# A change to a kernel

A Trainium2 kernel in Tile for eight cores. Each change is traced through the code before it is run; then its result is given, and at the end why.

## The reference

~~~python
import numpy as np
import jax
import jax.numpy as jnp
def _softmax(x, axis=-1):
    return jax.nn.softmax(x, axis=axis)
def _gelu(x):
    return jax.nn.gelu(x, approximate=True)
def _silu(x):
    return jax.nn.silu(x)
def _sigmoid(x):
    return jax.nn.sigmoid(x)
def _layernorm(x, axis=-1, eps=1e-05):
    m = jnp.mean(x, axis=axis, keepdims=True)
    v = jnp.var(x, axis=axis, keepdims=True)
    return (x - m) / jnp.sqrt(v + eps)
def _scatter_add(tgt, idx, src, axis=0):
    return tgt.at[idx].add(src)
def _segment_sum(src, seg, n):
    return jax.ops.segment_sum(src, seg, n)
kernel_name = 'mk_cond_resid_d2_seqx_r2_c152d2'
def setup_float32(seed: int=0):
    np.random.seed(seed)
    _w = jnp.asarray
    def _rec_inputs():
        import jax
        import jax.numpy as jnp
        _rk = jax.random.key(0)
        x = 8.748e-05 + 1 * jax.random.normal(jax.random.fold_in(_rk, 1), (4, 1024, 1024), jnp.float32)
        _lenS = 1024 - jax.random.randint(jax.random.fold_in(_rk, 7), (4,), 0, max(1, 1024 // 4) + 1, jnp.int32)
        _lenS2 = 1024 - jax.random.randint(jax.random.fold_in(_rk, 8), (4,), 0, max(1, 1024 // 4) + 1, jnp.int32)
        fside_BxSx1_0 = -0.00499425 + 1.0058 * jax.random.normal(jax.random.fold_in(_rk, 11), (4, 1024, 1), jnp.float32)
        cond_2048 = 0.00513981 + 1.0024 * jax.random.normal(jax.random.fold_in(_rk, 12), (4, 1024), jnp.float32)
        return (x, fside_BxSx1_0, cond_2048)
    x, fside_BxSx1_0, cond_2048 = _rec_inputs()
    def _L0_cond_setup():
        import jax, jax.numpy as jnp
        import numpy as np
        G, N, K = (16, 1024, 10240)
        key = jax.random.key(0)
        k1, k2, k3 = jax.random.split(key, 3)
        return {'emb_s': jax.random.normal(k1, (G, N, 1), dtype=jnp.float32), 'emb_t': jax.random.normal(k2, (G, 1, N), dtype=jnp.float32), 'attention_weights': jax.random.normal(k3, (G, N, N), dtype=jnp.float32), 'k': K}
    _L0_cond_all = _L0_cond_setup()
    _L0_cond_in = {k: v for k, v in _L0_cond_all.items() if k in ()}
    del _L0_cond_all
    def _L1_cond_setup():
        import jax, jax.numpy as jnp
        import numpy as np
        HEADS = 16
        EPS = 1e-06
        def _rms_norm(x, g):
            xf = x.astype(jnp.float32)
            y = xf * jax.lax.rsqrt(jnp.mean(xf * xf, axis=-1, keepdims=True) + EPS)
            return y.astype(x.dtype) * g
        key = jax.random.key(0)
        ks = jax.random.split(key, 6)
        b, n, dim, emb_dim = (4, 1024, 1024, 1024)
        d_head = dim // HEADS
        return {'x': jax.random.normal(ks[0], (b, n, dim), jnp.float32), 'emb': jax.random.normal(ks[1], (b, 1, emb_dim), jnp.float32), 'W_emb': jax.random.normal(ks[2], (emb_dim, 2 * dim), jnp.float32) * emb_dim ** (-0.5), 'b_emb': jnp.zeros((2 * dim,), jnp.float32), 'g_norm': jnp.ones((dim,), jnp.float32), 'W_qkv': jax.random.normal(ks[3], (dim, 3 * dim), jnp.float32) * dim ** (-0.5), 'g_q': jnp.ones((d_head,), jnp.float32), 'g_k': jnp.ones((d_head,), jnp.float32), 'W_out': jax.random.normal(ks[4], (dim, dim), jnp.float32) * dim ** (-0.5)}
    _L1_cond_all = _L1_cond_setup()
    _L1_cond_in = {k: v for k, v in _L1_cond_all.items() if k in ('W_emb', 'b_emb', 'g_norm', 'W_qkv', 'g_q', 'g_k', 'W_out')}
    del _L1_cond_all
    return {'x': x, 'fside_BxSx1_0': fside_BxSx1_0, 'cond_2048': cond_2048, 'L1_cond_W_emb': _L1_cond_in['W_emb'], 'L1_cond_b_emb': _L1_cond_in['b_emb'], 'L1_cond_g_norm': _L1_cond_in['g_norm'], 'L1_cond_W_qkv': _L1_cond_in['W_qkv'], 'L1_cond_g_q': _L1_cond_in['g_q'], 'L1_cond_g_k': _L1_cond_in['g_k'], 'L1_cond_W_out': _L1_cond_in['W_out']}
def reference_float32(x, fside_BxSx1_0, cond_2048, L1_cond_W_emb, L1_cond_b_emb, L1_cond_g_norm, L1_cond_W_qkv, L1_cond_g_q, L1_cond_g_k, L1_cond_W_out):
    import jax
    import jax.numpy as jnp
    def _L0_cond_ref(emb_s, emb_t, attention_weights, k):
        import jax, jax.numpy as jnp
        import numpy as np
        G, N, K = (16, 1024, 10240)
        g, n = (emb_s.shape[0], emb_s.shape[1])
        adj = emb_s * emb_t
        att = jax.nn.softmax(attention_weights, axis=-1) * (1.0 / np.sqrt(n).astype(np.float32))
        adj = adj * att
        diag = jnp.arange(n)
        adj = adj.at[:, diag, diag].set(-jnp.inf)
        flat = adj.reshape(g, n * n)
        _, idx = jax.lax.top_k(flat, k)
        rows = jnp.arange(g)[:, None]
        out = jnp.zeros((g, n * n), dtype=adj.dtype).at[rows, idx].set(1.0)
        return out.reshape(g, n, n)
    def _L1_cond_ref(x, emb, W_emb, b_emb, g_norm, W_qkv, g_q, g_k, W_out):
        import jax, jax.numpy as jnp
        import numpy as np
        HEADS = 16
        EPS = 1e-06
        def _rms_norm(x, g):
            xf = x.astype(jnp.float32)
            y = xf * jax.lax.rsqrt(jnp.mean(xf * xf, axis=-1, keepdims=True) + EPS)
            return y.astype(x.dtype) * g
        b, n, dim = x.shape
        h = HEADS
        d = dim // h
        scale_shift = emb @ W_emb + b_emb
        scale, shift = jnp.split(scale_shift, 2, axis=-1)
        xn = _rms_norm(x, g_norm) * (1.0 + scale) + shift
        qkv = xn @ W_qkv
        qkv = qkv.reshape(b, n, 3, h, d)
        q, k, v = jnp.moveaxis(qkv, 2, 0)
        q = jnp.swapaxes(q, 1, 2)
        k = jnp.swapaxes(k, 1, 2)
        v = jnp.swapaxes(v, 1, 2)
        q = _rms_norm(q, g_q)
        k = _rms_norm(k, g_k)
        logits = jnp.einsum('bhqd,bhkd->bhqk', q, k) * d ** (-0.5)
        attn = jax.nn.softmax(logits, axis=-1)
        o = jnp.einsum('bhqk,bhkd->bhqd', attn, v)
        o = jnp.swapaxes(o, 1, 2).reshape(b, n, dim)
        return o + o @ W_out
    x = x + _L0_cond_ref(fside_BxSx1_0, cond_2048[:, None, :], x, 10240)
    x = x + _L1_cond_ref(x, cond_2048[:, None, :], L1_cond_W_emb, L1_cond_b_emb, L1_cond_g_norm, L1_cond_W_qkv, L1_cond_g_q, L1_cond_g_k, L1_cond_W_out)
    return x
_drawn_inputs = setup_float32
def setup_float32(seed=0):
    import zlib
    import numpy as np
    out = dict(_drawn_inputs(seed))
    spreads = {'L1_cond_b_emb': (0.0, 0.1),
     'L1_cond_g_norm': (1.0, 0.6),
     'L1_cond_g_q': (1.0, 0.6),
     'L1_cond_g_k': (1.0, 0.6)}
    factors = {}
    for name, (base, spread) in spreads.items():
        noise = np.random.default_rng([zlib.crc32(name.encode()), seed]).standard_normal(out[name].shape)
        drawn = base * np.exp(spread * noise) if base else spread * noise
        out[name] = jnp.asarray(drawn.astype(out[name].dtype))
    for name, factor in factors.items():
        out[name] = (out[name] * factor).astype(out[name].dtype)
    return out
def setup_inputs():
    return {k: jnp.asarray(v).astype(jnp.bfloat16) for k, v in setup_float32(0).items()}
def reference(**inputs):
    out = reference_float32(**{k: v.astype(jnp.float32) for k, v in inputs.items()})
    return jax.tree.map(lambda v: v.astype(jnp.bfloat16), out)
~~~

## The kernel

This version passes the check below.

~~~python
import numpy as np
import concourse.bass as bass
import concourse.tile as tile
from concourse import mybir
from concourse.libnrt import (
    PhysicalAddress,
    get_dma_mask_from_physical,
    logical_to_physical_core_id,
)
from concourse.masks import make_identity
F32 = mybir.dt.float32
BF16 = mybir.dt.bfloat16
AF = mybir.ActivationFunctionType
ALU = mybir.AluOpType
AX = mybir.AxisListType
P = 128
K_TOP = 10240
SAMPLE_TARGET = 2340
GRID_S = [r / 2048 for r in (0.5, 0.75, 0.92, 1.06, 1.2, 1.7)]
GRID_E = [0.82, 0.89, 0.92, 0.945, 0.97, 1.0]
NF = 4
SUM_MIN, SUM_MAX = 1e-30, 1e36
WINDOW = 27.0
PAIR = ("core_a", "core_b")
ALL = ("core_a", "core_b", "hbm")
def input_shard_spec():
    return {
        "x": (PAIR, None, None),
        "fside_BxSx1_0": (PAIR, None, None),
        "L1_cond_W_emb": (None, ALL),
        "L1_cond_b_emb": (ALL,),
    }
def _peer(arm, rank):
    lg = arm.logical - arm.logical % 8 + rank
    phys = logical_to_physical_core_id(lg, arm.pa.node_id, trn_type="TRN2")
    pa = PhysicalAddress.from_phys(phys, arm.pa.node_id)
    return pa, get_dma_mask_from_physical(arm.pa.phys, phys)
def kernel(tc, ins, outs):
    nc = tc.nc
    from contextlib import ExitStack
    with ExitStack() as es:
        _body(es, tc, nc, ins, outs[0])
def _body(es, tc, nc, ins, out):
    x, fs, cond = ins["x"], ins["fside_BxSx1_0"], ins["cond_2048"]
    w_emb, b_emb = ins["L1_cond_W_emb"], ins["L1_cond_b_emb"]
    w_qkv, w_out = ins["L1_cond_W_qkv"], ins["L1_cond_W_out"]
    g_norm, g_q, g_k = ins["L1_cond_g_norm"], ins["L1_cond_g_q"], ins["L1_cond_g_k"]
    cst = es.enter_context(tc.sbuf_pool(name="cst", bufs=1))
    wts = es.enter_context(tc.sbuf_pool(name="wts", bufs=1))
    big = es.enter_context(tc.sbuf_pool(name="big", bufs=1))
    sm = es.enter_context(tc.sbuf_pool(name="sm", bufs=4))
    al = es.enter_context(tc.sbuf_pool(name="al", bufs=1))
    wk = es.enter_context(tc.sbuf_pool(name="wk", bufs=2))
    pmm = es.enter_context(tc.psum_pool(name="pmm", bufs=2))
    pms = es.enter_context(tc.psum_pool(name="pms", bufs=1))
    pss = es.enter_context(tc.psum_pool(name="pss", bufs=2))
    pso = es.enter_context(tc.psum_pool(name="pso", bufs=1))
    dram = es.enter_context(tc.tile_pool(name="dram", bufs=1, space=bass.MemoryType.DRAM))
    pid = nc.partition_id()
    batch = pid // 2
    half = pid % 2
    nc.scalar.preload_act_table_set("natural_log_exp_and_others")
    ident = cst.tile([P, P], BF16, name="ident")
    make_identity(nc, ident[:])
    ident_f = cst.tile([P, P], F32, name="ident_f")
    make_identity(nc, ident_f[:])
    ones_f = cst.tile([P, P], F32, name="ones_f")
    nc.gpsimd.memset(ones_f[:], 1.0)
    nhalf_f = cst.tile([P, P], F32, name="nhalf_f")
    nc.gpsimd.memset(nhalf_f[:], -0.5)
    ones_b = cst.tile([P, P], BF16, name="ones_b")
    nc.gpsimd.memset(ones_b[:], 1.0)
    nhalf_b = cst.tile([P, P], BF16, name="nhalf_b")
    nc.gpsimd.memset(nhalf_b[:], -0.5)
    c128 = cst.tile([P, 4], BF16, name="c128")
    nc.gpsimd.memset(c128[:], 128.0)
    bones = cst.tile([P, P], BF16, name="bones")
    nc.gpsimd.memset(bones[:], 0.0)
    nc.gpsimd.memset(bones[0:64, 0:64], 1.0)
    nc.gpsimd.memset(bones[64:128, 64:128], 1.0)
    eps = cst.tile([P, 1], F32, name="eps")
    nc.gpsimd.memset(eps[:], 1e-6)
    neg = cst.tile([P, P], F32, name="neg")
    nc.gpsimd.memset(neg[:], -3.0e38)
    own0 = half * 512
    oth0 = 512 - half * 512
    xt = big.tile([P, 4, 1024], BF16, name="xt")
    st = cst.tile([P, 4], BF16, name="st")
    trow = cst.tile([P, 1024], BF16, name="trow")
    nc.sync.dma_start(out=xt[:, 0, :], in_=x[0, bass.ds(own0, P), :])
    nc.scalar.dma_start(out=st[:], in_=fs[0, bass.ds(own0, 512), :].rearrange("(r p) o -> p (r o)", p=P))
    for r in range(1, 4):
        nc.sync.dma_start(out=xt[:, r, :], in_=x[0, bass.ds(own0 + r * P, P), :])
    nc.scalar.dma_start(out=trow[:], in_=cond[bass.ds(batch, 1), :].to_broadcast([P, 1024]))
    n_gr = len(GRID_S) + len(GRID_E) + 1
    consts = nc.inline_tensor(np.tile(np.concatenate([np.array(GRID_S + GRID_E + [1.0], dtype=np.float32)]), (P, 1)), name="consts")
    gr = cst.tile([P, n_gr], F32, name="gr")
    nc.sync.dma_start(out=gr[:], in_=consts[:, :])
    wemb_t = al.tile([P, 8, 256], BF16, name="wemb_t", offset=40960)
    cond_t = cst.tile([4, 1024], BF16, name="cond_t")
    nc.sync.dma_start(out=cond_t[:], in_=cond[:, :])
    bemb_t = cst.tile([P, 2], BF16, name="bemb_t")
    nc.sync.dma_start(out=bemb_t[:], in_=b_emb.rearrange("(j p) -> p j", p=P))
    nc.sync.dma_start(out=wemb_t[:], in_=w_emb.rearrange("(k p) n -> p k n", p=P))
    wqkv_t = wts.tile([P, 8, 3072], BF16, name="wqkv_t")
    wv = w_qkv.rearrange("(k p) n -> p k n", p=P)
    wout_t = wts.tile([P, 8, 1024], BF16, name="wout_t")
    def load_qkv(part, after=None):
        if after is not None:
            nc.gpsimd.tensor_copy(wqkv_t[0:1, 0, part * 1024 : part * 1024 + 1], after)
        nc.sync.dma_start(out=wqkv_t[:, :, part * 1024 : part * 1024 + 1024], in_=wv[:, :, part * 1024 : part * 1024 + 1024])
    load_qkv(1)
    eye4 = nc.inline_tensor(np.eye(4, dtype=np.float32), name="eye4")
    bsel = cst.tile([P, 4], F32, name="bsel")
    nc.sync.dma_start(out=bsel[:], in_=eye4[bass.ds(batch, 1), :].to_broadcast([P, 4]))
    gn = cst.tile([P, 8], BF16, name="gn")
    nc.sync.dma_start(out=gn[:], in_=g_norm.rearrange("(k p) -> p k", p=P))
    gqk = cst.tile([P, 2], BF16, name="gqk")
    for j, g in enumerate((g_q, g_k)):
        for i in range(2):
            nc.sync.dma_start(out=gqk[64 * i : 64 * i + 64, j : j + 1], in_=g.rearrange("(p o) -> p o", o=1))
    ss_mine = cst.tile([P, 8], F32, name="ss_mine")
    ss_all = cst.tile([P, 8, 8], F32, name="ss_all")
    fl_all = cst.tile([P, 8, 1], F32, name="fl_all")
    samp = cst.tile([P, 2, 128], F32, name="samp")
    cand = cst.tile([P, 2, 132], F32, name="cand")
    k_peer = big.tile([P, 8, 512], BF16, name="k_peer")
    v_own = big.tile([P, 2, 4, 8, 65], BF16, name="v_own")
    v_peer = big.tile([P, 2, 4, 8, 65], BF16, name="v_peer")
    recv = [dram.tile([P, 7, 2, 512], BF16, name=f"recv{r}") for r in range(4)]
    recv_s = [dram.tile([P, 7, 2, 512], BF16, name=f"recv_s{r}") for r in range(4)]
    for n in range(2):
        nc.gpsimd.memset(v_own[:, n, :, :, 64:65], 1.0)
    cc = es.enter_context(
        tc.collective(
            replica_groups=[list(range(8))],
            shared_outs=[fl_all[:], ss_all[:], samp[:, 1, :], cand[:, 1, :], k_peer[:], v_peer[:]] + [t[:] for t in recv + recv_s],
            sems=20,
        )
    )
    s_ss, s_smp, s_cand = cc.sems[:3]
    s_k, s_v, s_o, s_f = cc.sems[3:11], cc.sems[11:13], cc.sems[13:19], cc.sems[19]
    def swap(dst, src, sem):
        for arm in tc.SwitchCoreId([mybir.EngineType.Pool], n=128):
            pa, mask = _peer(arm, (arm.logical % 8) ^ 1)
            cc.remote_dma(dst, src, remote_sem=sem, pid=pa.pnc, routing_id=pa.rid, dma_engine_mask=mask)
            cc.wait_inc(sem, mask.bit_count(), acquire=[dst])
    v = al.tile([P, 4, 1024], F32, name="v", offset=0)
    exs = [al.tile([P, 1024], F32, name=f"ex{i}", offset=16384 + 4096 * i) for i in range(2)]
    sqs = [al.tile([P, 1024], BF16, name=f"sq{i}", offset=40960 + 2048 * i) for i in range(2)]
    ws = [al.tile([P, 1024], F32, name=f"w{i}", offset=24576 + 4096 * i) for i in range(3)]
    ws = [ws[0], ws[0], ws[1], ws[2]]
    sgs = [wk.tile([P, 1024], BF16, name=f"sg{i}", bufs=1) for i in range(2)]
    junk_a = al.tile([P, 1024], BF16, name="junk_a", offset=36864)
    junk_v = al.tile([P, 256], F32, name="junk_v", offset=38912)
    def gate_values(xr, sr, vr, base, ex, pool_max=False):
        eng = nc.gpsimd if pool_max else nc.vector
        m1 = wk.tile([P, 512], BF16, name="m1")
        eng.tensor_max(m1[:], xr[:, 0:512], xr[:, 512:1024])
        m2 = wk.tile([P, 256], BF16, name="m2")
        eng.tensor_max(m2[:], m1[:, 0:256], m1[:, 256:512])
        nmx = sm.tile([P, 1], F32, name="nmx")
        nc.vector.tensor_reduce(nmx[:], m2[:], AX.X, ALU.max, negate=True)
        ssum = sm.tile([P, 1], F32, name="ssum")
        nc.scalar.activation(ex[:], xr, AF.Exp, bias=nmx[:], accum_out=ssum[:])
        ci = sm.tile([P, 1], F32, name="ci")
        nc.vector.reciprocal(ci[:], ssum[:])
        nc.vector.tensor_scalar(ci[:], ci[:], sr, 1.0 / 32.0, ALU.mult, ALU.mult)
        nc.vector.scalar_tensor_tensor(vr, ex[:], ci[:], trow[:], ALU.mult, ALU.mult)
        nc.vector.copy_predicated(vr[:, bass.ds(base, P)], ident_f[:].bitcast(mybir.dt.uint32), neg[:])
    for r in range(4):
        gate_values(xt[:, r, :], st[:, r : r + 1], v[:, r, :], own0 + r * P, exs[r % 2])
        for j in range(4):
            c0 = 256 * r + 64 * j
            nc.vector.max(samp[:, 0, (4 * r + j) * 8 : (4 * r + j) * 8 + 8], v[:, r, c0 : c0 + 64])
    swap(samp[:, 1, :], samp[:, 0, :], s_smp)
    et_ps = pmm.tile([P, 8, 4], BF16, tag="mm", name="et_ps")
    for k in range(8):
        nc.tensor.transpose(et_ps[:, k, :], cond_t[:, k * P : k * P + P], ident[0:4, 0:4])
    embT = cst.tile([P, 8, 4], BF16, name="embT")
    nc.vector.tensor_copy(embT[:], et_ps[:])
    ss_ps = pmm.tile([P, 2, 4], F32, tag="mm", name="ss_ps")
    for j in range(2):
        for k in range(8):
            nc.tensor.matmul(ss_ps[:, j, :], lhsT=wemb_t[:, k, j * P : j * P + P], rhs=embT[:, k, :], start=k == 0, stop=k == 7)
    for j in range(2):
        nc.vector.tensor_scalar(ss_mine[:, 4 * j : 4 * j + 4], ss_ps[:, j, :], bemb_t[:, j : j + 1], None, ALU.add)
    inc = cc.remote_dma_broadcast_einops(ss_all[:], ss_mine[:], remote_sem=s_ss, repeat="R p f -> S p R f")
    def count_grid(data, tg, n, nd):
        cnt = sm.tile([P, 8], BF16, name="cnt")
        for g in range(n):
            if g < nd:
                nc.vector.tensor_scalar(junk_v[:].rearrange("p (a b) -> p a b", a=2), data, tg[:, g : g + 1], None, ALU.is_ge, ALU.add, accum_out=cnt[:, g : g + 1])
            else:
                nc.scalar.activation(junk_a[:, 0:256].rearrange("p (a b) -> p a b", a=2), data, AF.Sign, bias=tg[:, g : g + 1], scale=-1.0, accum_out=cnt[:, g : g + 1])
        c_ps = pmm.tile([P, 8], F32, tag="mm", name="c_ps")
        nc.tensor.matmul(c_ps[:, 0:nd], lhsT=ones_b[:], rhs=cnt[:, 0:nd], start=True, stop=True)
        nc.tensor.matmul(c_ps[:, nd:n], lhsT=ones_b[:], rhs=c128[:, 0 : n - nd], start=True, stop=False)
        nc.tensor.matmul(c_ps[:, nd:n], lhsT=nhalf_b[:], rhs=cnt[:, nd:n], start=False, stop=True)
        return c_ps
    def interp(tg, off, c_ps, n, target, sub, nxt, n2):
        tgn0 = sm.tile([P, 16], F32, name="tgn0")
        nc.gpsimd.tensor_scalar(tgn0[:, 0:n2], gr[:, nxt : nxt + n2], tg[:, 0:1], None, ALU.mult)
        dt_ = sm.tile([P, 16], F32, name="dt_")
        nc.gpsimd.tensor_sub(dt_[:, 0 : n - 1], tg[:, 1:n], tg[:, 0 : n - 1])
        num = sm.tile([P, 16], F32, name="num")
        nc.vector.tensor_scalar(num[:, 0:n], c_ps[:, 0:n], target, sub, ALU.subtract, ALU.add)
        den = sm.tile([P, 16], F32, name="den")
        nc.vector.scalar_tensor_tensor(den[:, 0 : n - 1], num[:, 0 : n - 1], 0.25, num[:, 1:n], ALU.add, ALU.subtract)
        nc.vector.reciprocal(den[:, 0 : n - 1], den[:, 0 : n - 1])
        nc.vector.scalar_tensor_tensor(num[:, 0 : n - 1], num[:, 0 : n - 1], 0.0, den[:, 0 : n - 1], ALU.max, ALU.mult)
        acc = sm.tile([P, 1], F32, name="acc")
        nc.vector.scalar_tensor_tensor(den[:, 0 : n - 1], num[:, 0 : n - 1], 1.0, dt_[:, 0 : n - 1], ALU.min, ALU.mult, accum_out=acc[:])
        tgn = sm.tile([P, 16], F32, name="tgn")
        nc.vector.scalar_tensor_tensor(tgn[:, 0:n2], gr[:, nxt : nxt + n2], acc[:], tgn0[:, 0:n2], ALU.mult, ALU.add)
        return tgn
    es.enter_context(nc.allow_low_precision(reason="integers up to 256 are exact in bf16"))
    n_s, n_e = len(GRID_S), len(GRID_E)
    one_c = n_s + n_e
    sv = samp[:].rearrange("p a (s e) -> p a s e", e=8)
    sg = sm.tile([P, 1], BF16, name="sg")
    with nc.allow_low_precision(reason="only places the search grid"):
        nc.vector.tensor_reduce(sg[:], sv[:, 0, :, 0], AX.X, ALU.add)
    t0_ps = pmm.tile([P, 1], F32, tag="mm", name="t0_ps")
    nc.tensor.matmul(t0_ps[:], lhsT=ones_b[:], rhs=sg[:], start=True, stop=True)
    tgs = sm.tile([P, 8], F32, name="tgs")
    nc.vector.tensor_scalar(tgs[:, 0:n_s], gr[:, 0:n_s], t0_ps[:], None, ALU.mult)
    load_qkv(2, samp[0:1, 1, 0:1])
    tge = interp(tgs, 0, count_grid(samp[:], tgs, n_s, 4), n_s, float(SAMPLE_TARGET), 0.0, n_s, n_e)
    t_hi = tge[:, n_e - 1 : n_e]
    for r in (3, 2, 0, 1):
        sgn = sgs[r - 2] if r >= 2 else junk_a
        nc.scalar.activation(sgn[:], v[:, r, :], AF.Sign, bias=t_hi, scale=-1.0, accum_out=cand[:, 0, 128 + r : 129 + r])
        if r >= 2:
            nc.gpsimd.tensor_mul(ws[r][:], v[:, r, :], sgn[:])
    for r in (0, 1, 3, 2):
        if r < 2:
            nc.vector.scalar_tensor_tensor(ws[r][:], v[:, r, :], t_hi, v[:, r, :], ALU.is_lt, ALU.mult)
        for j in range(4):
            nc.vector.max(cand[:, 0, (4 * r + j) * 8 : (4 * r + j) * 8 + 8], ws[r][:, 256 * j : 256 * j + 256])
    swap(cand[:, 1, :], cand[:, 0, :], s_cand)
    cc.wait_inc(s_ss, inc, acquire=[ss_all[:]])
    sst = cst.tile([P, 16, 4], F32, name="sst")
    nc.vector.tensor_mul(sst[:], ss_all[:].rearrange("p r (j b) -> p (r j) b", b=4), bsel[:].unsqueeze(1).to_broadcast([P, 16, 4]))
    sst_r = cst.tile([P, 16], F32, name="sst_r")
    nc.vector.tensor_reduce(sst_r[:], sst[:], AX.X, ALU.add)
    a_t = cst.tile([P, 8], F32, name="a_t")
    b_t = cst.tile([P, 8], F32, name="b_t")
    nc.vector.scalar_tensor_tensor(a_t[:], sst_r[:, 0:8], 1.0, gn[:], ALU.add, ALU.mult)
    nc.vector.tensor_copy(b_t[:], sst_r[:, 8:16])
    gg = cst.tile([P, 1], F32, name="gg")
    nc.vector.tensor_scalar(gg[:], gqk[:, 0:1], gqk[:, 1:2], None, ALU.mult)
    nc.vector.tensor_scalar(gg[:], gg[:], 0.125, None, ALU.mult)
    sg2 = sm.tile([P, 1], F32, name="sg2")
    nc.vector.tensor_reduce(sg2[:], cand[:, :, 128:132], AX.XY, ALU.add)
    m_ps = pmm.tile([P, 1], F32, tag="mm", name="m_ps")
    nc.tensor.matmul(m_ps[:], lhsT=nhalf_f[:], rhs=sg2[:], start=True, stop=True)
    rank = sm.tile([P, 1], F32, name="rank")
    nc.vector.tensor_scalar(rank[:], m_ps[:], -1.0, float(K_TOP - 524288), ALU.mult, ALU.add)
    E = cand[:, :, 0:128]
    load_qkv(0, cand[0:1, 1, 0:1])
    nc.gpsimd.tensor_copy(wout_t[0:1, 0, 0:1], cand[0:1, 1, 0:1])
    nc.sync.dma_start(out=wout_t[:], in_=w_out.rearrange("(k p) n -> p k n", p=P))
    tg2 = interp(tge, n_s, count_grid(E, tge, n_e, 4), n_e, rank[:], float(WINDOW), one_c, 1)
    t_w = tg2[:, 0:1]
    w2 = wk.tile([P, 2, 128], F32, name="w2")
    nc.vector.scalar_tensor_tensor(w2[:], E, t_w, E, ALU.is_lt, ALU.mult)
    few = sm.tile([P, 8], F32, name="few")
    nc.vector.max(few[:], w2[:].rearrange("p a b -> p (a b)"))
    f_ps = pss.tile([P, 2, 512], F32, tag="s", name="f_ps")
    for j in range(NF):
        nc.tensor.matmul(f_ps[:, 0, j * P : j * P + P], lhsT=few[:, j : j + 1].to_broadcast([P, P]), rhs=ident_f[:], start=True, stop=True)
    fv = wk.tile([P, NF * P], F32, name="fv", bufs=1)
    nc.scalar.copy(fv[:], f_ps[:, 0, 0 : NF * P])
    cw = sm.tile([P, 1], BF16, name="cw")
    nc.vector.tensor_scalar(w2[:], E, t_w, None, ALU.is_ge, ALU.add, accum_out=cw[:])
    cw_ps = pmm.tile([P, 1], F32, tag="mm", name="cw_ps")
    nc.tensor.matmul(cw_ps[:], lhsT=ones_b[:], rhs=cw[:], start=True, stop=True)
    rk = sm.tile([P, 8], F32, name="rk")
    jv = wk.tile([P, NF * P], BF16, name="jv", bufs=1)
    for j in range(2):
        nc.vector.tensor_scalar(jv[:], fv[:], few[:, j : j + 1], None, ALU.is_ge, ALU.add, accum_out=rk[:, j : j + 1])
    for j in range(2, NF):
        nc.scalar.activation(junk_a[:, 0 : NF * P], fv[:], AF.Sign, bias=few[:, j : j + 1], scale=-1.0, accum_out=rk[:, j : j + 1])
    rank2 = sm.tile([P, 1], F32, name="rank2")
    nc.vector.tensor_sub(rank2[:], rank[:], cw_ps[:])
    nc.vector.tensor_scalar(rk[:, 2:NF], rk[:, 2:NF], -0.5, 0.5 * (NF * P + 1), ALU.mult, ALU.add)
    sel = sm.tile([P, 8], F32, name="sel")
    tsel = sm.tile([P, 1], F32, name="tsel")
    nc.vector.scalar_tensor_tensor(sel[:, 0:NF], rk[:, 0:NF], rank2[:], few[:, 0:NF], ALU.is_equal, ALU.mult, accum_out=tsel[:])
    thr_ps = pmm.tile([P, 1], F32, tag="mm", name="thr_ps")
    nc.tensor.matmul(thr_ps[:], lhsT=ones_f[:], rhs=tsel[:], start=True, stop=True)
    thr = cst.tile([P, 1], F32, name="thr")
    nc.vector.tensor_copy(thr[:], thr_ps[:])
    xp = big.tile([P, 4, 1024], BF16, name="xp")
    xnT = al.tile([P, 8, 512], BF16, name="xnT", offset=45056)
    k_own = al.tile([P, 8, 512], BF16, name="k_own", offset=0)
    qT = al.tile([P, 8, 512], BF16, name="qT", offset=8192)
    def v_part(r, n):
        ps = pmm.tile([P, 512], F32, tag="mm", name="ps")
        for k in range(8):
            nc.tensor.matmul(ps[:], lhsT=xnT[:, k, r * P : r * P + P], rhs=wqkv_t[:, k, 2048 + n * 512 : 2560 + n * 512], start=k == 0, stop=k == 7)
        nc.vector.tensor_copy(v_own[:, n, r, :, 0:64], ps[:].rearrange("p (h d) -> p h d", d=64))
    def norm_rows():
        two = [pss.tile([P, 2, 512], F32, tag="s", name="tp") for _ in range(2)]
        banks = [t[:, j, :] for t in two for j in range(2)]
        banks += [pmm.tile([P, 512], F32, tag="mm", name="tpm")[:] for _ in range(2)]
        banks += [pms.tile([P, 512], F32, tag="ms", name="tps")[:], pso.tile([P, 512], F32, tag="o", name="tpo")[:]]
        for r in range(4):
            nc.vector.scalar_tensor_tensor(xp[:, r, :], v[:, r, :], thr[:], xt[:, r, :], ALU.is_ge, ALU.add)
            if r == 0:
                for _ in range(8):
                    nc.tensor.matmul(banks[7], lhsT=ident[:], rhs=xp[:, 0, 0:512], start=True, stop=True)
            sq = sqs[r % 2]
            ms = sm.tile([P, 1], F32, name="ms")
            nc.scalar.activation(sq[:], xp[:, r, :], AF.Square, accum_out=ms[:])
            rs = sm.tile([P, 1], F32, name="rs")
            nc.scalar.activation(rs[:], ms[:], AF.Ln, bias=eps[:], scale=1.0 / 1024)
            nc.scalar.activation(rs[:], rs[:], AF.Exp, scale=-0.5)
            dg = sm.tile([P, P], BF16, name="dg")
            nc.vector.tensor_scalar(dg[:], ident[:], rs[:], None, ALU.mult)
            for k in (4, 5, 0, 1, 2, 3, 6, 7):
                nc.tensor.matmul(banks[k][:, r * P : r * P + P], lhsT=xp[:, r, k * P : k * P + P], rhs=dg[:], start=True, stop=True)
        for j, k in enumerate((4, 5, 0, 1, 2, 3, 6, 7)):
            if j % 2 == 0:
                nc.vector.tensor_scalar(xnT[:, k, :], banks[k], a_t[:, k : k + 1], b_t[:, k : k + 1], ALU.mult, ALU.add)
            else:
                nc.scalar.activation(xnT[:, k, :], banks[k], AF.Identity, bias=b_t[:, k : k + 1], scale=a_t[:, k : k + 1])
    norm_rows()
    chk = sm.tile([P, 2], BF16, name="chk")
    nc.vector.tensor_scalar(w2[:], E, thr[:], None, ALU.is_ge, ALU.add, accum_out=chk[:, 0:1])
    j16 = sm.tile([P, 2, 16], F32, name="j16")
    cv = E.rearrange("p a (s e) -> p a s e", e=8)
    nc.vector.tensor_scalar(j16[:], cv[:, :, :, 7], thr[:], None, ALU.is_ge, ALU.add, accum_out=chk[:, 1:2])
    k_ps = pmm.tile([P, 2], F32, tag="mm", name="k_ps")
    nc.tensor.matmul(k_ps[:], lhsT=ones_b[:], rhs=chk[:], start=True, stop=True)
    bad = sm.tile([P, 3], F32, name="bad")
    nc.vector.tensor_scalar(bad[:, 0:1], k_ps[:, 0:1], rank[:], None, ALU.not_equal)
    nc.vector.tensor_scalar(bad[:, 1:2], thr[:], 0.0, None, ALU.is_le)
    nc.vector.tensor_copy(bad[:, 2:3], k_ps[:, 1:2])
    badi = cst.tile([P, 1], mybir.dt.int32, name="badi")
    bads = sm.tile([P, 1], F32, name="bads")
    nc.vector.tensor_reduce(bads[:], bad[:], AX.X, ALU.add)
    nc.vector.tensor_copy(badi[:], bads[:])
    flag = nc.values_load(badi[0:1, 0:1], min_val=0, max_val=1 << 24)
    with tc.If(flag != 0):
        vp = al.tile([P, 4, 1024], F32, name="vp", offset=24576)
        sp_ = sm.tile([P, 4], BF16, name="sp_")
        nc.sync.dma_start(out=sp_[:], in_=fs[0, bass.ds(oth0, 512), :].rearrange("(r p) o -> p (r o)", p=P))
        for r in range(4):
            xq = sqs[0]
            nc.sync.dma_start(out=xq[:], in_=x[0, bass.ds(oth0 + r * P, P), :])
            gate_values(xq[:], sp_[:, r : r + 1], vp[:, r, :], oth0 + r * P, exs[0])
        mx = sm.tile([P, 2], F32, name="mx")
        nc.vector.tensor_reduce(mx[:, 0:1], trow[:], AX.X, ALU.max, apply_absolute_value=True)
        sa = sm.tile([P, 8], F32, name="sa")
        nc.vector.tensor_copy(sa[:, 0:4], st[:])
        nc.vector.tensor_copy(sa[:, 4:8], sp_[:])
        nc.vector.tensor_reduce(mx[:, 1:2], sa[:], AX.X, ALU.max, apply_absolute_value=True)
        b_ps = pmm.tile([P, 1], F32, tag="mm", name="b_ps")
        nc.tensor.matmul(b_ps[:], lhsT=ones_f[:], rhs=mx[:, 1:2], start=True, stop=True)
        hi = cst.tile([P, 1], F32, name="hi")
        nc.vector.tensor_scalar(hi[:], b_ps[:], mx[:, 0:1], None, ALU.mult)
        nc.vector.tensor_scalar(thr[:], hi[:], -1.0, None, ALU.mult)
        big_junk = xp
        with tc.For_i(0, 52, 1):
            mid = sm.tile([P, 1], F32, name="mid")
            nc.vector.tensor_scalar(mid[:], thr[:], hi[:], 0.5, ALU.add, ALU.mult)
            bcn = sm.tile([P, 2], F32, name="bcn")
            for j, src in enumerate((v, vp)):
                nc.vector.tensor_scalar(big_junk[:], src[:], mid[:], None, ALU.is_ge, ALU.add, accum_out=bcn[:, j : j + 1])
            bc_ps = pmm.tile([P, 1], F32, tag="mm", name="bc_ps")
            for j in range(2):
                nc.tensor.matmul(bc_ps[:], lhsT=ones_f[:], rhs=bcn[:, j : j + 1], start=j == 0, stop=j == 1)
            ge = sm.tile([P, 2], F32, name="ge")
            nc.vector.tensor_scalar(ge[:, 0:1], bc_ps[:], float(K_TOP), None, ALU.is_ge)
            nc.vector.tensor_scalar(ge[:, 1:2], bc_ps[:], float(K_TOP), None, ALU.is_lt)
            nc.vector.copy_predicated(thr[:], ge[:, 0:1].bitcast(mybir.dt.uint32), mid[:])
            nc.vector.copy_predicated(hi[:], ge[:, 1:2].bitcast(mybir.dt.uint32), mid[:])
        norm_rows()
    for k in range(8):
        nc.gpsimd.tensor_add(wout_t[:, k, k * P : k * P + P], wout_t[:, k, k * P : k * P + P], ident[:])
    QB = (256, 128, 128)
    k_peer_of = lambda c: k_peer[:, c, :]
    sums = cst.tile([P, 64], F32, name="sums")
    def qk_chunk(c, which, dst, g):
        ps = pmm.tile([P, 512], F32, tag="mm", name="ps")
        col = which * 1024 + c * P
        for k in range(8):
            nc.tensor.matmul(ps[:], lhsT=wqkv_t[:, k, col : col + P], rhs=xnT[:, k, :], start=k == 0, stop=k == 7)
        raw = wk.tile([P, 512], BF16, name="raw")
        nc.vector.tensor_copy(raw[:], ps[:])
        s2 = wk.tile([P, 512], BF16, name="s2")
        nc.scalar.activation(s2[:], raw[:], AF.Square)
        ps2 = pms.tile([P, 512], F32, tag="ms", name="ps2")
        nc.tensor.matmul(ps2[:], lhsT=bones[:], rhs=s2[:], start=True, stop=True)
        rr = wk.tile([P, 512], F32, name="rr")
        nc.scalar.activation(rr[:], ps2[:], AF.Ln, bias=eps[:], scale=1.0 / 64)
        nc.scalar.activation(rr[:], rr[:], AF.Exp, scale=-0.5)
        if g is None:
            nc.vector.tensor_mul(dst[:, c, :], raw[:], rr[:])
        else:
            nc.vector.scalar_tensor_tensor(dst[:, c, :], raw[:], g[:], rr[:], ALU.mult, ALU.mult)
    o_n = al.tile([P, 4, 1024], BF16, name="o_n", offset=36864)
    ptt = [al.tile([P, 2, 2048], BF16, name=f"pt{j}", offset=16384 + 8192 * j) for j in range(2)]
    turn, turn_o = [0], [0]
    def scores(c, q0, qn, kts, pt):
        nk = 512 // qn
        for g in range(kts[0] // nk, (kts[-1] + 1) // nk):
            sp = pss.tile([P, 2, 512], F32, tag="s", name="sp")
            for j in range(nk):
                kt = g * nk + j
                src = k_own if kt < 4 else k_peer
                for i in range(2):
                    hs = slice(64 * i, 64 * i + 64)
                    nc.tensor.matmul(sp[:, i, j * qn : j * qn + qn], lhsT=src[hs, c, (kt % 4) * P : (kt % 4) * P + P], rhs=qT[hs, c, q0 : q0 + qn], start=True, stop=True)
            nc.scalar.activation(pt[:, :, g * 512 : g * 512 + 512], sp[:], AF.Exp)
    def values(c, q0, qn, pt):
        nq, r0 = qn // P, q0 // P
        op = pso.tile([P, 2, 2, 65], F32, tag="o", name="op")
        for q in range(nq):
            for i in range(2):
                for kt in range(8):
                    vs = v_own if kt < 4 else v_peer
                    nc.tensor.matmul(op[:, q, i, :], lhsT=pt[:, i, kt * qn + q * P : kt * qn + q * P + P], rhs=vs[:, c // 4, kt % 4, 2 * (c % 4) + i, :], start=kt == 0, stop=kt == 7)
        ri = sm.tile([P, 2, 2, 1], F32, name="ri")
        s0 = (4 * c + r0) * 2
        nc.vector.tensor_copy(sums[:, s0 : s0 + 2 * nq].rearrange("p (q i o) -> p q i o", i=2, o=1), op[:, 0:nq, :, 64:65])
        nc.vector.reciprocal(ri[:, 0:nq], op[:, 0:nq, :, 64:65])
        for q in range(nq):
            nc.vector.tensor_mul(o_n[:, r0 + q, c * P : c * P + P].rearrange("p (i d) -> p i d", i=2), op[:, q, :, 0:64], ri[:, q].to_broadcast([P, 2, 64]))
    def next_pt():
        turn[0] += 1
        return ptt[turn[0] % 2]
    fin = [big.tile([P, 2, 512], BF16, name=f"fin{r}") for r in range(4)]
    outv = out.rearrange("b (h s) (n m) -> (b h) s n m", h=2, n=2)
    def project(r, halves_done=None):
        tp = pms.tile([P, 8, P], BF16, tag="ms", name="tp2")
        for c in range(8):
            nc.tensor.transpose(tp[:, c, :], o_n[:, r, c * P : c * P + P], ident[:])
        oT = wk.tile([P, 8, P], BF16, name="oT")
        nc.vector.tensor_copy(oT[:], tp[:])
        for n in range(2):
            ps = pmm.tile([P, 512], F32, tag="mm", name="psf")
            for c in range(8):
                nc.tensor.matmul(ps[:], lhsT=oT[:, c, :], rhs=wout_t[:, c, n * 512 : n * 512 + 512], start=c == 0, stop=c == 7)
            nc.vector.tensor_add(fin[r][:, n, :], ps[:], xp[:, r, n * 512 : n * 512 + 512])
            if halves_done is not None:
                halves_done(n)
    def gather(sem, rows, n0=0, n1=2, recv=recv):
        for r in rows:
            nc.sync.dma_start(out=outv[0, r * P : r * P + P, n0:n1, :], in_=fin[r][:, n0:n1, :])
        for arm in tc.SwitchCoreId([mybir.EngineType.Pool, mybir.EngineType.SP], n=128):
            me = arm.logical % 8
            if me != 0:
                pa, mask = _peer(arm, 0)
                for r in rows:
                    cc.remote_dma(recv[r][:, me - 1, n0:n1, :], fin[r][:, n0:n1, :], remote_sem=sem, pid=pa.pnc, routing_id=pa.rid, dma_engine_mask=mask)
            else:
                tot = sum(len(rows) * get_dma_mask_from_physical(_peer(arm, q)[0].phys, arm.pa.phys).bit_count() for q in range(1, 8))
                cc.wait_inc(sem, tot, acquire=[recv[r][:, :, n0:n1, :] for r in rows])
                for r in rows:
                    nc.sync.dma_start(out=outv[1:8, r * P : r * P + P, n0:n1, :].rearrange("q s n m -> s q n m"), in_=recv[r][:, :, n0:n1, :])
    def kq(c):
        qk_chunk(c, 1, k_own, None)
        swap(k_peer[:, c, :], k_own[:, c, :], s_k[c])
        qk_chunk(c, 0, qT, gg)
    OWN, PEER = range(0, 4), range(4, 8)
    def check_sums():
        ok = cst.tile([P, 64], F32, name="ok")
        nc.vector.tensor_scalar(ok[:], sums[:], SUM_MIN, None, ALU.is_ge)
        ok2 = cst.tile([P, 64], F32, name="ok2")
        nc.vector.scalar_tensor_tensor(ok2[:], sums[:], SUM_MAX, ok[:], ALU.is_le, ALU.mult)
        fl_mine = cst.tile([P, 1], F32, name="fl_mine")
        nc.vector.tensor_reduce(fl_mine[:], ok2[:], AX.X, ALU.add)
        nc.vector.tensor_scalar(fl_mine[:], fl_mine[:], -1.0, 64.0, ALU.mult, ALU.add)
        inc_f = cc.remote_dma_broadcast_einops(fl_all[:], fl_mine[:], remote_sem=s_f, repeat="R p f -> S p R f")
        cc.wait_inc(s_f, inc_f, acquire=[fl_all[:]])
        fl_r = cst.tile([P, 1], F32, name="fl_r")
        nc.vector.tensor_reduce(fl_r[:], fl_all[:].rearrange("p r f -> p (r f)"), AX.X, ALU.add)
        fl_ps = pms.tile([P, 1], F32, tag="ms", name="fl_ps")
        nc.tensor.matmul(fl_ps[:], lhsT=ones_f[:], rhs=fl_r[:], start=True, stop=True)
        fl_i = cst.tile([P, 1], mybir.dt.int32, name="fl_i")
        nc.vector.tensor_copy(fl_i[:], fl_ps[:])
        return fl_i
    kq(0)
    pts = [next_pt()]
    scores(0, 0, 256, OWN, pts[0])
    kq(1)
    for r in range(4):
        v_part(r, 0)
    swap(v_peer[:, 0], v_own[:, 0], s_v[0])
    for c in range(8):
        scores(c, 0, 256, PEER, pts[c])
        if c < 7:
            pts.append(next_pt())
            scores(c + 1, 0, 256, OWN, pts[c + 1])
        values(c, 0, 256, pts[c])
        if c < 2:
            v_part(2 * c, 1)
            v_part(2 * c + 1, 1)
        if c == 1:
            swap(v_peer[:, 1], v_own[:, 1], s_v[1])
        if c < 6:
            kq(c + 2)
    work = [(c, r) for r in (2, 3) for c in range(8)]
    pt = next_pt()
    scores(0, 256, P, range(8), pt)
    acc = None
    for i, (c, r) in enumerate(work):
        if i < 15:
            ptn = next_pt()
            scores(work[i + 1][0], work[i + 1][1] * P, P, range(8), ptn)
        values(c, r * P, P, pt)
        pt = ptn
        if i in (0, 3):
            project(i // 3)
            gather(s_o[i // 3], (i // 3,))
        if i == 8:
            project(2)
            gather(s_o[2], (2,))
        if i >= 11:
            if acc is None:
                acc = [pmm.tile([P, 512], F32, tag="mm", name="acc") for _ in range(2)]
                todo = list(range(c + 1))
            else:
                todo = [c]
            tp = pms.tile([P, 8, P], BF16, tag="ms", name="tp3")
            oT = wk.tile([P, 8, P], BF16, name="oT")
            for t in todo:
                nc.tensor.transpose(tp[:, t, :], o_n[:, 3, t * P : t * P + P], ident[:])
            nc.vector.tensor_copy(oT[:, todo[0] : todo[-1] + 1, :], tp[:, todo[0] : todo[-1] + 1, :])
            for n in range(2):
                for t in todo:
                    nc.tensor.matmul(acc[n][:], lhsT=oT[:, t, :], rhs=wout_t[:, t, n * 512 : n * 512 + 512], start=t == 0, stop=t == 7)
    for n in range(2):
        nc.vector.tensor_add(fin[3][:, n, :], acc[n][:], xp[:, 3, n * 512 : n * 512 + 512])
        gather(s_o[3 + n], (3,), n, n + 1)
    fl_i = check_sums()
    unsafe = nc.values_load(fl_i[0:1, 0:1], min_val=0, max_val=1024)
    with tc.If(unsafe != 0):
        for c in range(8):
            for i in range(2):
                hs = slice(64 * i, 64 * i + 64)
                for r in range(4):
                    sp = pss.tile([P, 2, 512], F32, tag="s", name="sps")
                    for j, src in enumerate((k_own, k_peer)):
                        nc.tensor.matmul(sp[:, j, :], lhsT=qT[hs, c, r * P : r * P + P], rhs=src[hs, c, :], start=True, stop=True)
                    nmx = sm.tile([P, 1], F32, name="nmx2")
                    nc.vector.tensor_reduce(nmx[:], sp[:], AX.XY, ALU.max, negate=True)
                    pn = ptt[0][:, 0, 0:1024]
                    nc.scalar.activation(pn.rearrange("p (a b) -> p a b", a=2), sp[:], AF.Exp, bias=nmx[:])
                    tps = pms.tile([P, 8, P], BF16, tag="ms", name="tps")
                    for kt in range(8):
                        nc.tensor.transpose(tps[:, kt, :], pn[:, kt * P : kt * P + P], ident[:])
                    pT = ptt[1][:, 0, 0:1024].rearrange("p (a b) -> p a b", a=8)
                    nc.vector.tensor_copy(pT, tps[:])
                    op = pso.tile([P, 2, 65], F32, tag="o", name="ops")
                    for kt in range(8):
                        vs = v_own if kt < 4 else v_peer
                        nc.tensor.matmul(op[:, 0, :], lhsT=pT[:, kt, :], rhs=vs[:, c // 4, kt % 4, 2 * (c % 4) + i, :], start=kt == 0, stop=kt == 7)
                    ri = sm.tile([P, 1], F32, name="ri2")
                    nc.vector.reciprocal(ri[:], op[:, 0, 64:65])
                    h0 = (2 * c + i) * 64
                    nc.vector.tensor_scalar(o_n[:, r, h0 : h0 + 64], op[:, 0, 0:64], ri[:], None, ALU.mult)
        for r in range(4):
            project(r)
        gather(s_o[5], (0, 1, 2, 3), recv=recv_s)
~~~

## The check

Each version is built for the chip and then run in the instruction-level simulator with its race detector on. The run must end, and the outputs must be finite and agree with the reference within bounds. A version can fail by a data race, a semaphore race, a deadlock, NaN or inf, wrong values, a read of memory that it has not written, or a refusal by the build. The simulator fills memory that was never written with NaN and refuses most reads of bytes that still belong to an earlier tile. Tile gives a tile its slot at its first write; tiles of one tag take their slots in the order in which the code first writes them, while other ready work may be reordered; a deadlock over slots is found when the kernel is built.

## Change 1, to the kernel above

~~~diff
--- before.py
+++ after.py
@@ -135,11 +135,12 @@
         tc.collective(
             replica_groups=[list(range(8))],
             shared_outs=[fl_all[:], ss_all[:], samp[:, 1, :], cand[:, 1, :], k_peer[:], v_peer[:]] + [t[:] for t in recv + recv_s],
-            sems=20,
+            sems=22,
         )
     )
     s_ss, s_smp, s_cand = cc.sems[:3]
     s_k, s_v, s_o, s_f = cc.sems[3:11], cc.sems[11:13], cc.sems[13:19], cc.sems[19]
+    s_x = cc.sems[20:22]
     def swap(dst, src, sem):
         for arm in tc.SwitchCoreId([mybir.EngineType.Pool], n=128):
             pa, mask = _peer(arm, (arm.logical % 8) ^ 1)
@@ -338,48 +339,8 @@
     nc.vector.tensor_scalar(bad[:, 0:1], k_ps[:, 0:1], rank[:], None, ALU.not_equal)
     nc.vector.tensor_scalar(bad[:, 1:2], thr[:], 0.0, None, ALU.is_le)
     nc.vector.tensor_copy(bad[:, 2:3], k_ps[:, 1:2])
-    badi = cst.tile([P, 1], mybir.dt.int32, name="badi")
-    bads = sm.tile([P, 1], F32, name="bads")
+    bads = cst.tile([P, 1], F32, name="bads")
     nc.vector.tensor_reduce(bads[:], bad[:], AX.X, ALU.add)
-    nc.vector.tensor_copy(badi[:], bads[:])
-    flag = nc.values_load(badi[0:1, 0:1], min_val=0, max_val=1 << 24)
-    with tc.If(flag != 0):
-        vp = al.tile([P, 4, 1024], F32, name="vp", offset=24576)
-        sp_ = sm.tile([P, 4], BF16, name="sp_")
-        nc.sync.dma_start(out=sp_[:], in_=fs[0, bass.ds(oth0, 512), :].rearrange("(r p) o -> p (r o)", p=P))
-        for r in range(4):
-            xq = sqs[0]
-            nc.sync.dma_start(out=xq[:], in_=x[0, bass.ds(oth0 + r * P, P), :])
-            gate_values(xq[:], sp_[:, r : r + 1], vp[:, r, :], oth0 + r * P, exs[0])
-        mx = sm.tile([P, 2], F32, name="mx")
-        nc.vector.tensor_reduce(mx[:, 0:1], trow[:], AX.X, ALU.max, apply_absolute_value=True)
-        sa = sm.tile([P, 8], F32, name="sa")
-        nc.vector.tensor_copy(sa[:, 0:4], st[:])
-        nc.vector.tensor_copy(sa[:, 4:8], sp_[:])
-        nc.vector.tensor_reduce(mx[:, 1:2], sa[:], AX.X, ALU.max, apply_absolute_value=True)
-        b_ps = pmm.tile([P, 1], F32, tag="mm", name="b_ps")
-        nc.tensor.matmul(b_ps[:], lhsT=ones_f[:], rhs=mx[:, 1:2], start=True, stop=True)
-        hi = cst.tile([P, 1], F32, name="hi")
-        nc.vector.tensor_scalar(hi[:], b_ps[:], mx[:, 0:1], None, ALU.mult)
-        nc.vector.tensor_scalar(thr[:], hi[:], -1.0, None, ALU.mult)
-        big_junk = xp
-        with tc.For_i(0, 52, 1):
-            mid = sm.tile([P, 1], F32, name="mid")
-            nc.vector.tensor_scalar(mid[:], thr[:], hi[:], 0.5, ALU.add, ALU.mult)
-            bcn = sm.tile([P, 2], F32, name="bcn")
-            for j, src in enumerate((v, vp)):
-                nc.vector.tensor_scalar(big_junk[:], src[:], mid[:], None, ALU.is_ge, ALU.add, accum_out=bcn[:, j : j + 1])
-            bc_ps = pmm.tile([P, 1], F32, tag="mm", name="bc_ps")
-            for j in range(2):
-                nc.tensor.matmul(bc_ps[:], lhsT=ones_f[:], rhs=bcn[:, j : j + 1], start=j == 0, stop=j == 1)
-            ge = sm.tile([P, 2], F32, name="ge")
-            nc.vector.tensor_scalar(ge[:, 0:1], bc_ps[:], float(K_TOP), None, ALU.is_ge)
-            nc.vector.tensor_scalar(ge[:, 1:2], bc_ps[:], float(K_TOP), None, ALU.is_lt)
-            nc.vector.copy_predicated(thr[:], ge[:, 0:1].bitcast(mybir.dt.uint32), mid[:])
-            nc.vector.copy_predicated(hi[:], ge[:, 1:2].bitcast(mybir.dt.uint32), mid[:])
-        norm_rows()
-    for k in range(8):
-        nc.gpsimd.tensor_add(wout_t[:, k, k * P : k * P + P], wout_t[:, k, k * P : k * P + P], ident[:])
     QB = (256, 128, 128)
     k_peer_of = lambda c: k_peer[:, c, :]
     sums = cst.tile([P, 64], F32, name="sums")
@@ -474,6 +435,7 @@
         fl_mine = cst.tile([P, 1], F32, name="fl_mine")
         nc.vector.tensor_reduce(fl_mine[:], ok2[:], AX.X, ALU.add)
         nc.vector.tensor_scalar(fl_mine[:], fl_mine[:], -1.0, 64.0, ALU.mult, ALU.add)
+        nc.vector.tensor_add(fl_mine[:], fl_mine[:], bads[:])
         inc_f = cc.remote_dma_broadcast_einops(fl_all[:], fl_mine[:], remote_sem=s_f, repeat="R p f -> S p R f")
         cc.wait_inc(s_f, inc_f, acquire=[fl_all[:]])
         fl_r = cst.tile([P, 1], F32, name="fl_r")
@@ -537,8 +499,57 @@
         nc.vector.tensor_add(fin[3][:, n, :], acc[n][:], xp[:, 3, n * 512 : n * 512 + 512])
         gather(s_o[3 + n], (3,), n, n + 1)
     fl_i = check_sums()
-    unsafe = nc.values_load(fl_i[0:1, 0:1], min_val=0, max_val=1024)
+    unsafe = nc.values_load(fl_i[0:1, 0:1], min_val=0, max_val=1 << 24)
     with tc.If(unsafe != 0):
+        v = al.tile([P, 4, 1024], F32, name="v_s", offset=0)
+        exs = [al.tile([P, 1024], F32, name="ex_s", offset=16384)]
+        vp = al.tile([P, 4, 1024], F32, name="vp", offset=24576)
+        sqs = [al.tile([P, 1024], BF16, name=f"sq_s{i}", offset=40960 + 2048 * i) for i in range(2)]
+        sp_ = sm.tile([P, 4], BF16, name="sp_")
+        nc.sync.dma_start(out=sp_[:], in_=fs[0, bass.ds(oth0, 512), :].rearrange("(r p) o -> p (r o)", p=P))
+        for r in range(4):
+            gate_values(xt[:, r, :], st[:, r : r + 1], v[:, r, :], own0 + r * P, exs[0])
+            nc.sync.dma_start(out=sqs[0][:], in_=x[0, bass.ds(oth0 + r * P, P), :])
+            gate_values(sqs[0][:], sp_[:, r : r + 1], vp[:, r, :], oth0 + r * P, exs[0])
+        mx = sm.tile([P, 2], F32, name="mx")
+        nc.vector.tensor_reduce(mx[:, 0:1], trow[:], AX.X, ALU.max, apply_absolute_value=True)
+        sa = sm.tile([P, 8], F32, name="sa")
+        nc.vector.tensor_copy(sa[:, 0:4], st[:])
+        nc.vector.tensor_copy(sa[:, 4:8], sp_[:])
+        nc.vector.tensor_reduce(mx[:, 1:2], sa[:], AX.X, ALU.max, apply_absolute_value=True)
+        b_ps = pmm.tile([P, 1], F32, tag="mm", name="b_ps")
+        nc.tensor.matmul(b_ps[:], lhsT=ones_f[:], rhs=mx[:, 1:2], start=True, stop=True)
+        hi = cst.tile([P, 1], F32, name="hi")
+        nc.vector.tensor_scalar(hi[:], b_ps[:], mx[:, 0:1], None, ALU.mult)
+        nc.vector.tensor_scalar(thr[:], hi[:], -1.0, None, ALU.mult)
+        big_junk = xp
+        with tc.For_i(0, 52, 1):
+            mid = sm.tile([P, 1], F32, name="mid")
+            nc.vector.tensor_scalar(mid[:], thr[:], hi[:], 0.5, ALU.add, ALU.mult)
+            bcn = sm.tile([P, 2], F32, name="bcn")
+            for j, src in enumerate((v, vp)):
+                nc.vector.tensor_scalar(big_junk[:], src[:], mid[:], None, ALU.is_ge, ALU.add, accum_out=bcn[:, j : j + 1])
+            bc_ps = pmm.tile([P, 1], F32, tag="mm", name="bc_ps")
+            for j in range(2):
+                nc.tensor.matmul(bc_ps[:], lhsT=ones_f[:], rhs=bcn[:, j : j + 1], start=j == 0, stop=j == 1)
+            ge = sm.tile([P, 2], F32, name="ge")
+            nc.vector.tensor_scalar(ge[:, 0:1], bc_ps[:], float(K_TOP), None, ALU.is_ge)
+            nc.vector.tensor_scalar(ge[:, 1:2], bc_ps[:], float(K_TOP), None, ALU.is_lt)
+            nc.vector.copy_predicated(thr[:], ge[:, 0:1].bitcast(mybir.dt.uint32), mid[:])
+            nc.vector.copy_predicated(hi[:], ge[:, 1:2].bitcast(mybir.dt.uint32), mid[:])
+        norm_rows()
+        k_own = al.tile([P, 8, 512], BF16, name="k_own_s", offset=0)
+        qT = al.tile([P, 8, 512], BF16, name="qT_s", offset=8192)
+        ptt = [al.tile([P, 2, 2048], BF16, name=f"pt_s{j}", offset=16384 + 8192 * j) for j in range(2)]
+        o_n = al.tile([P, 4, 1024], BF16, name="o_n_s", offset=36864)
+        for c in range(8):
+            qk_chunk(c, 1, k_own, None)
+            qk_chunk(c, 0, qT, gg)
+        for r in range(4):
+            for n in range(2):
+                v_part(r, n)
+        swap(k_peer[:], k_own[:], s_x[0])
+        swap(v_peer[:], v_own[:], s_x[1])
         for c in range(8):
             for i in range(2):
                 hs = slice(64 * i, 64 * i + 64)
~~~

### Trace

1. Hunks in order.
 - `sems=20` becomes `sems=22`, and `s_x = cc.sems[20:22]` names the two new semaphores.
 - `badi`, the tensor_copy into it, `flag` and the whole first `tc.If(flag != 0)` go. `bads` moves from pool `sm` to `cst`. The last two removed lines are `for k in range(8):` and `nc.gpsimd.tensor_add(wout_t[:, k, k * P : k * P + P], ..., ident[:])`; they stood outside the If.
 - `check_sums` gains `nc.vector.tensor_add(fl_mine[:], fl_mine[:], bads[:])`.
 - `unsafe` gets `max_val=1 << 24`.
 - The last If gains new `al` tiles (`v_s`, `ex_s`, `vp`, `sq_s0/1`, `k_own_s`, `qT_s`, `pt_s0/1`, `o_n_s`), the bisection, `norm_rows()`, the projections and two swaps on `s_x`.

2. Semaphores. `cc.sems[3:11]`, `[11:13]`, `[13:19]` and `[19]` use indices 0 to 19 with the first three. Indices 20 and 21 need a count of 22, which `sems=22` gives. Each is used by one swap with its own `wait_inc`, so no other increment can meet those waits.

3. `bads` as an operand. It is [P,1] F32 in SBUF, written by `tensor_reduce(bads[:], bad[:], ...)` in full, before `check_sums` is traced. The tensor_add has [P,1] inputs, both starting at partition 0, so the two-input quadrant warning does not apply. In `cst`, with bufs=1 and a name of its own, no later tile takes its slot. Closed.

4. Size of the flag. `bad[:, 2:3]` is a count over 32 values on each of 128 partitions, at most 4096; two more bits make 4098. `fl_mine` is at most 64 + 4098. Summed over 8 ranks and 128 partitions this is 1024 * 4162 = 4,261,888, below 1 << 24 and exact in F32. All cores sum the same eight contributions, so all take the same branch. Closed by `fl_r` and the `ones_f` matmul.

5. Main path without the first If: does anything need its wait? `norm_rows()` is called before it and writes `xp` and `xnT` in full. `k_own` at offset 0 covers bytes 0 to 8191, `qT` 8192 to 16383; both lie on `v` (16384 bytes). The last main reads of `v` are the four `scalar_tensor_tensor(xp[:, r, :], v[:, r, :], ...)`. Tile releases `v` after its accessors, so `k_own` waits for those four. `k_own` in fact also needs `xnT`, which follows them. Closed.
 The checks on `thr` still read `E` and `w2`, neither of which is in `al`.

6. Bytes inside the last If. `v_s` 0-16384, `ex_s` 16384-20480, `vp` 24576-40960, `sq_s` 40960-45056, `xnT` 45056-53248: disjoint. Afterwards `k_own_s` 0-8192, `qT_s` 8192-16384, `pt_s` 16384-32768, `o_n_s` 36864-45056. They overlie `v_s`, `ex_s`, `vp` and `sq_s`, whose last readers are the bisection loop and `norm_rows()`, ahead in the code. Does `norm_rows` see the right names? It reads `v` and `sqs` as closure variables of `_body`, rebound at that point to the new tiles. `scores` and `values` are not called again; `project` reads `o_n`, rebound. `qk_chunk` gets its destination as an argument. First reads: `v_s` and `vp` are filled by `gate_values` for r = 0..3, and `xt`, `st` and `trow` are still held in `big` and `cst`. Written before read in every case.

7. PSUM in that If. `norm_rows` takes two `s` tiles (2 banks each), two `mm`, one `ms` and one `o`: 8 banks. The two `acc` tiles holding `mm` are freed by the `tensor_add` into `fin[3]`; `fl_ps` on `ms` is freed by the copy to `fl_i`. No cycle appears.

8. Could a swap in the If overwrite the peer's `k_peer` or `v_peer` while main reads of it run? Entry follows `cc.wait_inc(s_f, inc_f, ...)`. Each core's `fl_mine` depends on all 64 columns of `sums`, those on `op`, and `op` on the matmuls that read `v_peer` and on `pt`, which depends on the scores that read `k_peer`. So the s_f contributions come after all such reads on every core. Ordered.

9. Now the other removed lines: who adds the identity to `wout_t`? The reference returns `o + o @ W_out`. In the kernel `project` forms `ps` with `rhs=wout_t[:, c, ...]` and then `nc.vector.tensor_add(fin[r][:, n, :], ps[:], xp[:, r, ...])`. `xp` holds x plus the gate, nothing of `o`. So the bare `o` term came only from `wout_t + I`: block k of rows, columns k*P to k*P+P, plus `ident`.
 Searching the added lines for a replacement: the new If goes from `norm_rows()` straight to `k_own = al.tile(...)`, with no write to `wout_t`. The remaining writes to `wout_t` are the one-element `tensor_copy(wout_t[0:1, 0, 0:1], ...)` and the load `nc.sync.dma_start(out=wout_t[:], in_=w_out...)`. Nothing else touches it.

10. Trips. i = 0: `project(0)` gives `fin[0] = xp + o @ W_out` and `gather(s_o[0], (0,))` sends it. i = 8: `project(2)` likewise. i = 11 to 15: `acc` accumulates with the same `wout_t`, and row block 3 is sent by halves. All four row blocks on all eight cores lack `o`. The fallback's `project(r)` lacks it too, so either branch has the fault.

11. Is `o` small enough to hide within bounds? xn is normalised x times (1 + scale), plus shift, where scale and shift come from cond @ W_emb with entries of order 1. The shift part is the same for all tokens of a batch, so its product with W_qkv's value columns, of order 1 per entry, is unchanged by softmax averaging. Hence `o` has entries of order 1, comparable with x itself. The loss is an error of the size of the output. It stays finite: ordinary sums and a plain bf16 weight.

12. Does anything fail earlier? The new DMA and gate lines reuse forms already traced for a similar block; the operand shapes match ([P,1024] inputs, [P,1] biases). Whether the builder takes fixed-offset tiles first written inside an If is not settled by the Trainium skill; the earlier version wrote `vp` at a fixed offset in an If, which is only weak support. Copying from `k_own[:]` whole to `k_peer[:]` keeps equal shapes [P,8,512], and `v_peer`/`v_own` are both [P,2,4,8,65].

13. Weighing. Ordering, slots, banks and semaphores close. The missing identity add is certain on every schedule and on both branches. Forecast: the version builds, runs to the end with finite output, and misses the reference because the residual `o` is absent.

Verdict before the run: it gives wrong values (chance of passing: 3 in 100).

### Result

The version gave wrong values.

~~~text
AssertionError: relative error 5.750859e-01 > 2e-2
assert 0.5750859323099885 < 0.02
~~~

## Trying a fix

Step 9 found it. The relative error 5.750859e-01 against 2e-2 is its missing residual: with `x`, `o` and `o @ W_out` each near unit variance, losing `o` gives about sqrt(1/3) = 0.577. The `ident` addition into `wout_t` must return before every `project` and `acc` matmul.

~~~diff
--- before.py
+++ after.py
@@ -342,4 +342,6 @@
     bads = cst.tile([P, 1], F32, name="bads")
     nc.vector.tensor_reduce(bads[:], bad[:], AX.X, ALU.add)
+    for k in range(8):
+        nc.gpsimd.tensor_add(wout_t[:, k, k * P : k * P + P], wout_t[:, k, k * P : k * P + P], ident[:])
     QB = (256, 128, 128)
     k_peer_of = lambda c: k_peer[:, c, :]
~~~

The eight additions run once, after the load of `wout_t` and before its first matmul, so all four row blocks and the fallback's `project(r)` regain `o`. No slot, semaphore or byte is added, and Pool touches only SBUF. The failing run already reached the comparison without a race. A small second numerical fault hidden under 0.575 remains possible, but the main path is otherwise the passing kernel's. Chance of passing: 95 in 100.

The patched version passed the check.

The run confirms that the missing additions were the whole printed fault; it does not show that the fallback branch ran or gives right values, and the patched version was not run on a chip. The patch cures the fault. It takes back only two removed lines, and the merged If, the new swaps and the moved search all stay, so nothing that the change set out to do is given up.

## Why change 1 failed

The rule that decides the case is algebra read from the reference and the code: o @ (W + I) = o @ W + o. A term folded into a weight is lost wherever that weight is used without the fold. Before the change the loop stood outside `tc.If(flag != 0)`, after the load of `wout_t`, and so ran on every core whatever the flag. A chip would compute the same incomplete sum, so it would be harmed too; this was not run there.

The trace in hindsight. The forecast was right, by the real cause. Step 9 decided it, by asking who still adds `ident` to `wout_t`; steps 10 and 11 carry it to every row block and to a large error, and they hold. Step 5 says that the checks on `thr` read `w2`, but they read `E` and write `w2`; this is harmless, since neither lies in `al`. Step 6 slips in two harmless details: the last reader of `ex_s` and of the `sq_s` tile that is read at all is `gate_values`, not the bisection loop or `norm_rows()`, and `norm_rows()` only writes the `sq_s` tiles. All these accesses stand ahead of the tiles that overlie them. Step 12 left open whether the builder accepts the fixed-offset `al` tiles first written inside the If; the patched version keeps those lines and passes, so the build takes them. The same pass leaves the semaphore, slot and bank arguments of steps 2 to 8 unchallenged, though the printed results do not show whether the fallback branch ran. Step 11 estimated the size of `o` without an exact figure, and the size of the reported error agrees with it.

To carry over. When a conditional block is moved, compare the removed lines with the added ones to the end: a line after the block that runs unconditionally, such as an identity folded into a weight, may carry a term of the reference.
